# First version of a two-layer gated recurrence in raw Bass: chunked projections on TensorE, per-step gates on five hand-synchronised engines

A Trainium2 kernel in raw Bass, reviewed for correctness before it was run.

## The reference

~~~python
import numpy as np
import jax
import jax.numpy as jnp
def _softmax(x, axis=-1):
    return jax.nn.softmax(x, axis=axis)
def _gelu(x):
    return jax.nn.gelu(x, approximate=True)
def _silu(x):
    return jax.nn.silu(x)
def _sigmoid(x):
    return jax.nn.sigmoid(x)
def _layernorm(x, axis=-1, eps=1e-05):
    m = jnp.mean(x, axis=axis, keepdims=True)
    v = jnp.var(x, axis=axis, keepdims=True)
    return (x - m) / jnp.sqrt(v + eps)
def _scatter_add(tgt, idx, src, axis=0):
    return tgt.at[idx].add(src)
def _segment_sum(src, seg, n):
    return jax.ops.segment_sum(src, seg, n)
kernel_name = 'mk_cond_resid_d2_seqx_r2_667f55'
def setup_inputs(seed: int=0):
    np.random.seed(seed)
    _w = jnp.asarray
    def _rec_inputs():
        import jax
        import jax.numpy as jnp
        _rk = jax.random.key(seed)
        x = 0.0001044 + 1 * jax.random.normal(jax.random.fold_in(_rk, 1), (2, 2048, 512), jnp.float32)
        _lenS = 2048 - jax.random.randint(jax.random.fold_in(_rk, 7), (2,), 0, max(1, 2048 // 4) + 1, jnp.int32)
        _lenS2 = 2048 - jax.random.randint(jax.random.fold_in(_rk, 8), (2,), 0, max(1, 2048 // 4) + 1, jnp.int32)
        cond_1024 = 0.00141218 + 0.997886 * jax.random.normal(jax.random.fold_in(_rk, 11), (2, 512), jnp.float32)
        return (x, cond_1024)
    x, cond_1024 = _rec_inputs()
    def _L0_cond_setup():
        import jax, jax.numpy as jnp
        import numpy as np
        B, T, C = (64, 256, 512)
        key = jax.random.key(seed)
        ks = jax.random.split(key, 17)
        s_in = 1.0 / np.sqrt(C)
        def lin(kw, kb, fan_in):
            s = 1.0 / np.sqrt(fan_in)
            W = jax.random.uniform(kw, (C, fan_in), jnp.float32, -s, s)
            b = jax.random.uniform(kb, (C,), jnp.float32, -s, s)
            return (W, b)
        Wxz, bxz = lin(ks[0], ks[1], C)
        Whz, bhz = lin(ks[2], ks[3], C)
        Wxr, bxr = lin(ks[4], ks[5], C)
        Whr, bhr = lin(ks[6], ks[7], C)
        Wxh, bxh = lin(ks[8], ks[9], C)
        Whh, bhh = lin(ks[10], ks[11], C)
        Whq, bhq = lin(ks[12], ks[13], C)
        X = jax.random.normal(ks[14], (B, T, C), jnp.float32)
        h0 = jax.random.normal(ks[15], (B, C), jnp.float32)
        return {'X': X, 'h0': h0, 'Wxz': Wxz, 'bxz': bxz, 'Whz': Whz, 'bhz': bhz, 'Wxr': Wxr, 'bxr': bxr, 'Whr': Whr, 'bhr': bhr, 'Wxh': Wxh, 'bxh': bxh, 'Whh': Whh, 'bhh': bhh, 'Whq': Whq, 'bhq': bhq}
    _L0_cond_all = _L0_cond_setup()
    _L0_cond_in = {k: v for k, v in _L0_cond_all.items() if k in ('Wxz', 'bxz', 'Whz', 'bhz', 'Wxr', 'bxr', 'Whr', 'bhr', 'Wxh', 'bxh', 'Whh', 'bhh', 'Whq', 'bhq')}
    del _L0_cond_all
    def _L1_cond_setup():
        import jax, jax.numpy as jnp
        import numpy as np
        INPUT_DIM = 512
        LATENT_DIM = 512
        key = jax.random.key(seed)
        ks = jax.random.split(key, 8)
        B, T = (64, 256)
        concat_dim = INPUT_DIM + LATENT_DIM
        s = lambda fan_in: 1.0 / np.sqrt(fan_in)
        return {'x': jax.random.normal(ks[0], (B, T, INPUT_DIM), dtype=jnp.float32), 'h0': jax.random.normal(ks[1], (B, LATENT_DIM), dtype=jnp.float32), 'w_W': jax.random.uniform(ks[2], (concat_dim, 2 * LATENT_DIM), jnp.float32, -s(concat_dim), s(concat_dim)), 'w_b': jax.random.uniform(ks[3], (2 * LATENT_DIM,), jnp.float32, -s(concat_dim), s(concat_dim)), 'wx_W': jax.random.uniform(ks[4], (INPUT_DIM, LATENT_DIM), jnp.float32, -s(INPUT_DIM), s(INPUT_DIM)), 'wx_b': jax.random.uniform(ks[5], (LATENT_DIM,), jnp.float32, -s(INPUT_DIM), s(INPUT_DIM)), 'wh_W': jax.random.uniform(ks[6], (LATENT_DIM, LATENT_DIM), jnp.float32, -s(LATENT_DIM), s(LATENT_DIM)), 'wh_b': jax.random.uniform(ks[7], (LATENT_DIM,), jnp.float32, -s(LATENT_DIM), s(LATENT_DIM))}
    _L1_cond_all = _L1_cond_setup()
    _L1_cond_in = {k: v for k, v in _L1_cond_all.items() if k in ('w_W', 'w_b', 'wx_W', 'wx_b', 'wh_W', 'wh_b')}
    del _L1_cond_all
    return {'x': x, 'cond_1024': cond_1024, 'L0_cond_Wxz': _L0_cond_in['Wxz'], 'L0_cond_bxz': _L0_cond_in['bxz'], 'L0_cond_Whz': _L0_cond_in['Whz'], 'L0_cond_bhz': _L0_cond_in['bhz'], 'L0_cond_Wxr': _L0_cond_in['Wxr'], 'L0_cond_bxr': _L0_cond_in['bxr'], 'L0_cond_Whr': _L0_cond_in['Whr'], 'L0_cond_bhr': _L0_cond_in['bhr'], 'L0_cond_Wxh': _L0_cond_in['Wxh'], 'L0_cond_bxh': _L0_cond_in['bxh'], 'L0_cond_Whh': _L0_cond_in['Whh'], 'L0_cond_bhh': _L0_cond_in['bhh'], 'L0_cond_Whq': _L0_cond_in['Whq'], 'L0_cond_bhq': _L0_cond_in['bhq'], 'L1_cond_w_W': _L1_cond_in['w_W'], 'L1_cond_w_b': _L1_cond_in['w_b'], 'L1_cond_wx_W': _L1_cond_in['wx_W'], 'L1_cond_wx_b': _L1_cond_in['wx_b'], 'L1_cond_wh_W': _L1_cond_in['wh_W'], 'L1_cond_wh_b': _L1_cond_in['wh_b']}
def reference(x, cond_1024, L0_cond_Wxz, L0_cond_bxz, L0_cond_Whz, L0_cond_bhz, L0_cond_Wxr, L0_cond_bxr, L0_cond_Whr, L0_cond_bhr, L0_cond_Wxh, L0_cond_bxh, L0_cond_Whh, L0_cond_bhh, L0_cond_Whq, L0_cond_bhq, L1_cond_w_W, L1_cond_w_b, L1_cond_wx_W, L1_cond_wx_b, L1_cond_wh_W, L1_cond_wh_b):
    import jax
    import jax.numpy as jnp
    def _L0_cond_ref(X, h0, Wxz, bxz, Whz, bhz, Wxr, bxr, Whr, bhr, Wxh, bxh, Whh, bhh, Whq, bhq):
        import jax, jax.numpy as jnp
        import numpy as np
        B, T, C = (64, 256, 512)
        Xz = jnp.einsum('btc,hc->tbh', X, Wxz) + bxz
        Xr = jnp.einsum('btc,hc->tbh', X, Wxr) + bxr
        Xh = jnp.einsum('btc,hc->tbh', X, Wxh) + bxh
        def step(H, xs):
            xz, xr, xh = xs
            Z = jax.nn.sigmoid(xz + H @ Whz.T + bhz)
            R = jax.nn.sigmoid(xr + H @ Whr.T + bhr)
            H_tilda = jnp.tanh(xh + R * H @ Whh.T + bhh)
            H_new = Z * H + (1.0 - Z) * H_tilda
            Y = H_new @ Whq.T + bhq
            return (H_new, Y)
        _, Ys = jax.lax.scan(step, h0, (Xz, Xr, Xh))
        return jnp.transpose(Ys, (1, 0, 2))
    def _L1_cond_ref(x, h0, w_W, w_b, wx_W, wx_b, wh_W, wh_b):
        import jax, jax.numpy as jnp
        import numpy as np
        INPUT_DIM = 512
        LATENT_DIM = 512
        xT = jnp.swapaxes(x, 0, 1)
        def step(h, x_t):
            fused = jax.nn.sigmoid(jnp.concatenate([x_t, h], axis=-1) @ w_W + w_b)
            hidden_state, output_state = jnp.split(fused, 2, axis=-1)
            memory_state = x_t @ wx_W + wx_b + hidden_state * (h @ wh_W + wh_b)
            h_new = output_state * h + (1.0 - output_state) * jnp.tanh(memory_state)
            return (h_new, h_new)
        _, hs = jax.lax.scan(step, h0, xT)
        return jnp.swapaxes(hs, 0, 1)
    x = x + _L0_cond_ref(x, cond_1024, L0_cond_Wxz, L0_cond_bxz, L0_cond_Whz, L0_cond_bhz, L0_cond_Wxr, L0_cond_bxr, L0_cond_Whr, L0_cond_bhr, L0_cond_Wxh, L0_cond_bxh, L0_cond_Whh, L0_cond_bhh, L0_cond_Whq, L0_cond_bhq)
    x = x + _L1_cond_ref(x, cond_1024, L1_cond_w_W, L1_cond_w_b, L1_cond_wx_W, L1_cond_wx_b, L1_cond_wh_W, L1_cond_wh_b)
    return x
_drawn_inputs = setup_inputs
def setup_inputs(seed=0):
    import zlib
    import numpy as np
    out = dict(_drawn_inputs(seed))
    spreads = {}
    factors = {'cond_1024': 3.557,
     'L0_cond_bxz': 24.041,
     'L0_cond_Whz': 4.227,
     'L0_cond_bhz': 26.163,
     'L0_cond_Wxr': 8.0,
     'L0_cond_bxr': 200.0,
     'L0_cond_Whr': 8.0,
     'L0_cond_bhr': 200.0,
     'L0_cond_bxh': 4.403,
     'L0_cond_bhh': 4.351,
     'L1_cond_w_b': 25.599,
     'L1_cond_wx_b': 2.814,
     'L1_cond_wh_b': 5.718}
    for name, (base, spread) in spreads.items():
        noise = np.random.default_rng([zlib.crc32(name.encode()), seed]).standard_normal(out[name].shape)
        drawn = base * np.exp(spread * noise) if base else spread * noise
        out[name] = jnp.asarray(drawn.astype(out[name].dtype))
    for name, factor in factors.items():
        out[name] = (out[name] * factor).astype(out[name].dtype)
    return out
~~~

## The kernel

A first version; none has passed the check yet.

The kernel runs the two residual recurrent layers as a software pipeline over 64 chunks of 32 time steps, with layer 1 one chunk behind layer 0. Input projections and the layer-0 output projection are done per chunk as dense matmuls. Each step's recurrent products land as two rows in each of four PSUM quadrants, and a 32×32 VectorE transpose turns them back to the feature-on-partition layout. All five engines are ordered by hand with counting semaphores whose targets come from the loop indices, and chunk loads and stores overlap the steps.

~~~python
import numpy as np
from contextlib import ExitStack
import concourse.bass as bass
from concourse import mybir
P = 128
Q = 32
G = P // Q
def gated_recurrences(nc: bass.Bass, x_t, h_init, w_rz, w_h, w_fow, w_x0, w_y, w_x1, bias, out_t):
    fp32 = mybir.dt.float32
    ALU = mybir.AluOpType
    ACT = mybir.ActivationFunctionType
    CHUNKS, _, J, TS, B = x_t.shape
    JB = J * B
    N = TS * B
    UNROLL = 4
    assert TS % UNROLL == 0 and CHUNKS >= 2
    ctx = ExitStack()
    with ctx:
        def sb(name, shape):
            return ctx.enter_context(nc.sbuf_tensor(name, shape, fp32))
        def ps(name, shape):
            return ctx.enter_context(nc.psum_tensor(name, shape, fp32))
        def sem(name):
            return ctx.enter_context(nc.semaphore(name))
        wrz = sb("wrz", [P, J, G, 2 * P])
        wh = sb("wh", [P, J, G, P])
        wfow = sb("wfow", [P, J, G, 3 * P])
        wx0 = sb("wx0", [P, J, 3, J, P])
        wy = sb("wy", [P, J, 1, J, P])
        wx1 = sb("wx1", [P, J, 3, J, P])
        biases = sb("biases", [P, 11, J])
        bias0 = sb("bias0", [P, 3, J])
        hidden_bias = sb("hidden_bias", [P, J, B])
        x_in = sb("x_in", [P, J, N])
        x_res = sb("x_res", [P, J, N])
        x1 = sb("x1", [P, J, N])
        h0_seq = sb("h0_seq", [P, J, N])
        result = sb("result", [P, J, N])
        proj0 = sb("proj0", [P, TS, 3 * JB])
        proj1 = sb("proj1", [P, TS, 3 * JB])
        h0 = sb("h0", [P, J, B])
        rz_t = sb("rz_t", [P, 2 * P])
        h_t = sb("h_t", [P, P])
        r_pre = sb("r_pre", [P, J, B])
        z_pre = sb("z_pre", [P, J, B])
        h_pre = sb("h_pre", [P, J, B])
        r = sb("r", [P, J, B])
        z = sb("z", [P, J, B])
        z_not = sb("z_not", [P, J, B])
        rh = sb("rh", [P, J, B])
        cand0 = sb("cand0", [P, J, B])
        kept0 = sb("kept0", [P, J, B])
        new0 = sb("new0", [P, J, B])
        h1 = sb("h1", [P, J, B])
        fow_t = sb("fow_t", [P, 3 * P])
        fo_pre = sb("fo_pre", [P, 2 * J, B])
        fo = sb("fo", [P, 2 * J, B])
        o_not = sb("o_not", [P, J, B])
        hid = sb("hid", [P, J, B])
        gated = sb("gated", [P, J, B])
        mem = sb("mem", [P, J, B])
        cand1 = sb("cand1", [P, J, B])
        kept1 = sb("kept1", [P, J, B])
        new1 = sb("new1", [P, J, B])
        bank_rz = ps("bank_rz", [P, 512])
        bank_h = ps("bank_h", [P, 512])
        bank_fow = ps("bank_fow", [P, 512])
        bank_chunk = [ps(f"bank_chunk{n}", [P, 512]) for n in range(5)]
        weights_in = sem("weights_in")
        consts_in = sem("consts_in")
        x_in_loaded = sem("x_in_loaded")
        x_res_loaded = sem("x_res_loaded")
        x_in_used = sem("x_in_used")
        out_stored = sem("out_stored")
        setup = sem("setup")
        y_mm, x1_ready = sem("y_mm"), sem("x1_ready")
        p0_mm, p0_ready = sem("p0_mm"), sem("p0_ready")
        p1_mm, p1_ready = sem("p1_mm"), sem("p1_ready")
        rz_mm, h_mm = sem("rz_mm"), sem("h_mm")
        r_turned, r_summed, r_done = sem("r_turned"), sem("r_summed"), sem("r_done")
        z_turned, z_summed, z_done = sem("z_turned"), sem("z_summed"), sem("z_done")
        rh_done = sem("rh_done")
        h_turned, h_summed, cand0_done = sem("h_turned"), sem("h_summed"), sem("cand0_done")
        kept0_done, new0_done, h0_done = sem("kept0_done"), sem("new0_done"), sem("h0_done")
        h0_kept = sem("h0_kept")
        fow_mm, fow_turned, fo_summed = sem("fow_mm"), sem("fow_turned"), sem("fo_summed")
        fo_done, o_not_done = sem("fo_done"), sem("o_not_done")
        hid_done, gated_done, mem_done = sem("hid_done"), sem("gated_done"), sem("mem_done")
        cand1_done, kept1_done, new1_done = sem("cand1_done"), sem("kept1_done"), sem("new1_done")
        h1_done, result_done = sem("h1_done"), sem("result_done")
        WEIGHTS = [(wx0, w_x0), (wrz, w_rz), (wh, w_h), (wy, w_y), (wx1, w_x1), (wfow, w_fow)]
        block = ctx.enter_context(nc.Block())
        def steps(eng, layer0, layer1, body):
            with eng.Fori(0, TS // UNROLL) as i:
                for u in range(UNROLL):
                    t = i * UNROLL + u
                    body(t, *(None if c is None else eng.snap(c * TS + t) for c in (layer0, layer1)))
        def turned(t, first, count):
            return t[:, first * Q:(first + count) * Q].rearrange("p (j c) -> p j c", c=Q)[:, :, 0:B]
        def columns(t, step):
            return t[:, :, bass.ds(step * B, B)]
        def proj(t, step, first, count):
            return t[:, bass.ds(step, 1), first * JB:(first + count) * JB].rearrange("p a (j b) -> p (a j) b", b=B)
        @block.sync
        def _(eng):
            eng.dma_start(x_in[:], x_t[0].rearrange("p j t b -> p j (t b)")).then_inc(x_in_loaded, 16)
            eng.dma_start(biases[:], bias).then_inc(consts_in, 16)
            eng.dma_start(h0[:], h_init).then_inc(consts_in, 16)
            eng.dma_start(h1[:], h_init).then_inc(consts_in, 16)
            for to, of in WEIGHTS:
                eng.dma_start(to[:], of).then_inc(weights_in, 16)
            def next_in(c):
                eng.wait_ge(x_in_used, c + 1)
                eng.dma_start(x_in[:], x_t[bass.ds(c + 1, 1)].rearrange("a p j t b -> p (a j) (t b)")).then_inc(x_in_loaded, 16)
            def next_res(c):
                eng.wait_ge(x1_ready, c * 1)
                eng.dma_start(x_res[:], x_t[bass.ds(c, 1)].rearrange("a p j t b -> p (a j) (t b)")).then_inc(x_res_loaded, 16)
            def store(c):
                eng.wait_ge(result_done, (c + 1) * TS)
                eng.dma_start(out_t[bass.ds(c, 1)].rearrange("a p j t b -> p (a j) (t b)"), result[:]).then_inc(out_stored, 16)
            next_in(0)
            eng.dma_start(x_res[:], x_t[0].rearrange("p j t b -> p j (t b)")).then_inc(x_res_loaded, 16)
            with eng.Fori(1, CHUNKS - 1) as c:
                next_in(c)
                next_res(c)
                store(c - 1)
            next_res(CHUNKS - 1)
            store(CHUNKS - 2)
            store(CHUNKS - 1)
            eng.wait_ge(out_stored, 16 * CHUNKS)
        @block.tensor
        def _(eng):
            def chunk_product(w, m, of, bank):
                for j in range(J):
                    for k in range(J):
                        last = nc.tensor.matmul(bank[:, j * N:(j + 1) * N], w[:, k, m, j, :], of[:, k, :],
                                                start=(k == 0), stop=(k == J - 1))
                return last
            def y_product(c):
                eng.wait_ge(h0_kept, (c + 1) * TS)
                chunk_product(wy, 0, h0_seq, bank_chunk[0]).then_inc(y_mm, 1)
            def proj0_products(c):
                eng.wait_ge(x_in_loaded, (c + 1) * 16)
                for m in range(3):
                    last = chunk_product(wx0, m, x_in, bank_chunk[1 + m]).then_inc(p0_mm, 1)
                nc.tensor.nop().then_inc(x_in_used, 1)
            def proj1_products(c):
                eng.wait_ge(x1_ready, c + 1)
                for m in range(3):
                    if m == 2:
                        eng.wait_ge(p0_ready, 3 * c + 4)
                    chunk_product(wx1, m, x1, bank_chunk[(4, 0, 1)[m]]).then_inc(p1_mm, 1)
            def recurrent(w, state, bank, n, ks):
                for k in ks:
                    for g in range(G):
                        last = nc.tensor.matmul(bank[Q * g:Q * g + B, 0:n], state[:, k, :], w[:, k, g, :],
                                                start=(k == 0), stop=(k == J - 1), skip_group_check=True)
                return last
            def step(t, s0, s1):
                if s0 is not None:
                    eng.wait_ge(h0_done, s0)
                    recurrent(wrz, h0, bank_rz, 2 * P, range(J)).then_inc(rz_mm, 1)
                if s1 is not None:
                    eng.wait_ge(h1_done, s1)
                    recurrent(wfow, h1, bank_fow, 3 * P, range(J // 2))
                if s0 is not None:
                    eng.wait_ge(rh_done, s0 + 1)
                    recurrent(wh, rh, bank_h, P, range(J)).then_inc(h_mm, 1)
                if s1 is not None:
                    recurrent(wfow, h1, bank_fow, 3 * P, range(J // 2, J)).then_inc(fow_mm, 1)
            eng.wait_ge(weights_in, 16 * len(WEIGHTS))
            eng.wait_ge(consts_in, 48)
            eng.wait_ge(setup, 3)
            proj0_products(0)
            steps(eng, 0, None, step)
            with eng.Fori(1, CHUNKS) as c:
                y_product(c - 1)
                proj0_products(c)
                proj1_products(c - 1)
                steps(eng, c, c - 1, step)
            y_product(CHUNKS - 1)
            eng.wait_ge(x1_ready, CHUNKS)
            for m in range(3):
                chunk_product(wx1, m, x1, bank_chunk[(4, 0, 1)[m]]).then_inc(p1_mm, 1)
            steps(eng, None, CHUNKS - 1, step)
        @block.scalar
        def _(eng):
            def step(t, s0, s1):
                if s0 is not None:
                    eng.wait_ge(r_summed, s0 + 1)
                    nc.scalar.activation(r[:], r_pre[:], ACT.Sigmoid).then_inc(r_done, 1)
                    eng.wait_ge(z_summed, s0 + 1)
                    nc.scalar.activation(z[:], z_pre[:], ACT.Sigmoid)
                    nc.scalar.activation(z_not[:], z_pre[:], ACT.Sigmoid, scale=-1.0).then_inc(z_done, 1)
                    eng.wait_ge(h_summed, s0 + 1)
                    nc.scalar.activation(cand0[:], h_pre[:], ACT.Tanh).then_inc(cand0_done, 1)
                if s1 is not None:
                    eng.wait_ge(fo_summed, s1 + 1)
                    nc.scalar.activation(fo[:], fo_pre[:], ACT.Sigmoid).then_inc(fo_done, 1)
                    nc.scalar.activation(o_not[:], fo_pre[:, J:2 * J, :], ACT.Sigmoid, scale=-1.0).then_inc(o_not_done, 1)
                    eng.wait_ge(mem_done, s1 + 1)
                    nc.scalar.activation(cand1[:], mem[:], ACT.Tanh).then_inc(cand1_done, 1)
            steps(eng, 0, None, step)
            with eng.Fori(1, CHUNKS) as c:
                steps(eng, c, c - 1, step)
            steps(eng, None, CHUNKS - 1, step)
        @block.vector
        def _(eng):
            def spread(column, name_j):
                return column.unsqueeze(2).to_broadcast([P, J, name_j])
            def set_up():
                for n, bank in enumerate((bank_rz, bank_h, bank_fow)):
                    nc.vector.memset(bank[:], 0.0).then_inc(setup, 1)
                eng.wait_ge(consts_in, 48)
                nc.vector.tensor_tensor(bias0[:], biases[:, 0:3, :], biases[:, 3:6, :], ALU.add)
                for b in range(B):
                    nc.vector.tensor_copy(hidden_bias[:, :, b], biases[:, 10, :])
                nc.vector.nop().then_inc(setup, 1)
                eng.wait_ge(setup, 4)
            def into_steps(t, m, bank, column):
                for b in range(B):
                    to = t[:, :, m * JB:(m + 1) * JB].rearrange("p t (j b) -> p b j t", b=B)[:, b]
                    of = bank[:, 0:J * N].rearrange("p (j t b) -> p b j t", j=J, b=B)[:, b]
                    last = nc.vector.tensor_tensor(to, of, column.unsqueeze(2).to_broadcast([P, J, TS]), ALU.add)
                return last
            def make_x1(c):
                eng.wait_ge(y_mm, c + 1)
                eng.wait_ge(x_res_loaded, (c + 1) * 16)
                for j in range(J):
                    last = nc.vector.scalar_tensor_tensor(out=x1[:, j, :], in0=bank_chunk[0][:, j * N:(j + 1) * N],
                                                          scalar=biases[:, 6, j:j + 1], in1=x_res[:, j, :],
                                                          op0=ALU.add, op1=ALU.add)
                last.then_inc(x1_ready, 1)
            def take_proj0(c):
                for m in range(3):
                    eng.wait_ge(p0_mm, 3 * c + m + 1)
                    into_steps(proj0, m, bank_chunk[1 + m], bias0[:, m, :]).then_inc(p0_ready, 1)
            def take_proj1(c):
                for m in range(3):
                    eng.wait_ge(p1_mm, 3 * c + m + 1)
                    into_steps(proj1, m, bank_chunk[(4, 0, 1)[m]], biases[:, 7 + m, :]).then_inc(p1_ready, 1)
            def step(t, s0, s1):
                if s0 is not None:
                    eng.wait_ge(rz_mm, s0 + 1)
                    nc.vector.transpose(rz_t[:, 0:P], bank_rz[:, 0:P]).then_inc(r_turned, 1)
                    eng.wait_ge(r_turned, s0 + 1)
                    nc.vector.tensor_tensor(r_pre[:], turned(rz_t, 0, J), proj(proj0, t, 0, 1), ALU.add).then_inc(r_summed, 1)
                    nc.vector.transpose(rz_t[:, P:2 * P], bank_rz[:, P:2 * P]).then_inc(z_turned, 1)
                    eng.wait_ge(r_done, s0 + 1)
                    nc.vector.tensor_tensor(rh[:], r[:], h0[:], ALU.mult).then_inc(rh_done, 1)
                    eng.wait_ge(z_turned, s0 + 1)
                    nc.vector.tensor_tensor(z_pre[:], turned(rz_t, J, J), proj(proj0, t, 1, 1), ALU.add).then_inc(z_summed, 1)
                    eng.wait_ge(z_done, s0 + 1)
                    nc.vector.tensor_tensor(kept0[:], z[:], h0[:], ALU.mult).then_inc(kept0_done, 1)
                    eng.wait_ge(h_mm, s0 + 1)
                    nc.vector.transpose(h_t[:], bank_h[:, 0:P]).then_inc(h_turned, 1)
                    eng.wait_ge(h_turned, s0 + 1)
                    nc.vector.tensor_tensor(h_pre[:], turned(h_t, 0, J), proj(proj0, t, 2, 1), ALU.add).then_inc(h_summed, 1)
                    eng.wait_ge(cand0_done, s0 + 1)
                    nc.vector.tensor_tensor(new0[:], z_not[:], cand0[:], ALU.mult).then_inc(new0_done, 1)
                    eng.wait_ge(new0_done, s0 + 1)
                    eng.wait_ge(kept0_done, s0 + 1)
                    eng.wait_ge(h0_kept, s0)
                    nc.vector.tensor_tensor(h0[:], new0[:], kept0[:], ALU.add).then_inc(h0_done, 1)
                if s1 is not None:
                    eng.wait_ge(fow_mm, s1 + 1)
                    nc.vector.transpose(fow_t[:], bank_fow[:, 0:3 * P]).then_inc(fow_turned, 1)
                    eng.wait_ge(fow_turned, s1 + 1)
                    nc.vector.tensor_tensor(fo_pre[:], turned(fow_t, 0, 2 * J), proj(proj1, t, 0, 2), ALU.add).then_inc(fo_summed, 1)
                    nc.vector.tensor_tensor(hid[:], turned(fow_t, 2 * J, J), hidden_bias[:], ALU.add).then_inc(hid_done, 1)
                    eng.wait_ge(hid_done, s1 + 1)
                    eng.wait_ge(fo_done, s1 + 1)
                    nc.vector.tensor_tensor(gated[:], fo[:, 0:J, :], hid[:], ALU.mult).then_inc(gated_done, 1)
                    eng.wait_ge(gated_done, s1 + 1)
                    nc.vector.tensor_tensor(mem[:], gated[:], proj(proj1, t, 2, 1), ALU.add).then_inc(mem_done, 1)
                    nc.vector.tensor_tensor(kept1[:], fo[:, J:2 * J, :], h1[:], ALU.mult).then_inc(kept1_done, 1)
                    eng.wait_ge(o_not_done, s1 + 1)
                    eng.wait_ge(cand1_done, s1 + 1)
                    nc.vector.tensor_tensor(new1[:], o_not[:], cand1[:], ALU.mult).then_inc(new1_done, 1)
                    eng.wait_ge(new1_done, s1 + 1)
                    eng.wait_ge(kept1_done, s1 + 1)
                    eng.wait_ge(result_done, s1)
                    nc.vector.tensor_tensor(h1[:], new1[:], kept1[:], ALU.add).then_inc(h1_done, 1)
            set_up()
            take_proj0(0)
            eng.wait_ge(p0_ready, 3)
            steps(eng, 0, None, step)
            with eng.Fori(1, CHUNKS) as c:
                eng.wait_ge(result_done, (c - 1) * TS)
                make_x1(c - 1)
                take_proj0(c)
                take_proj1(c - 1)
                eng.wait_ge(p0_ready, 3 * c + 3)
                eng.wait_ge(p1_ready, 3 * c)
                eng.wait_ge(setup, 4)
                steps(eng, c, c - 1, step)
            eng.wait_ge(result_done, (CHUNKS - 1) * TS)
            make_x1(CHUNKS - 1)
            take_proj1(CHUNKS - 1)
            eng.wait_ge(p1_ready, 3 * CHUNKS)
            steps(eng, None, CHUNKS - 1, step)
        @block.gpsimd
        def _(eng):
            def step(t, s0, s1):
                if s0 is not None:
                    eng.wait_ge(h0_done, s0 + 1)
                    nc.gpsimd.tensor_copy(columns(h0_seq, t), h0[:]).then_inc(h0_kept, 1)
                if s1 is not None:
                    eng.wait_ge(h1_done, s1 + 1)
                    nc.gpsimd.tensor_tensor(columns(result, t), columns(x1, t), h1[:], ALU.add).then_inc(result_done, 1)
            steps(eng, 0, None, step)
            with eng.Fori(1, CHUNKS) as c:
                eng.wait_ge(y_mm, c)
                eng.wait_ge(out_stored, (c - 1) * 16)
                eng.wait_ge(consts_in, 48)
                steps(eng, c, c - 1, step)
            eng.wait_ge(out_stored, (CHUNKS - 1) * 16)
            steps(eng, None, CHUNKS - 1, step)
TS = 32
def kernel(x, cond_1024, L0_cond_Wxz, L0_cond_bxz, L0_cond_Whz, L0_cond_bhz, L0_cond_Wxr, L0_cond_bxr,
           L0_cond_Whr, L0_cond_bhr, L0_cond_Wxh, L0_cond_bxh, L0_cond_Whh, L0_cond_bhh, L0_cond_Whq,
           L0_cond_bhq, L1_cond_w_W, L1_cond_w_b, L1_cond_wx_W, L1_cond_wx_b, L1_cond_wh_W, L1_cond_wh_b):
    import concourse.bacc as bacc
    from concourse.bass_utils import run_bass_kernel_spmd
    x = np.asarray(x)
    Bt, T, C = x.shape
    J = C // P
    def features(a, axis):
        a = np.moveaxis(np.asarray(a), axis, 0)
        rest = a.shape[1:]
        a = a.reshape(G, J, Q, *rest).swapaxes(1, 2).reshape(P, J, *rest)
        return a
    def streamed(*mats):
        rows = [features(m, 0).reshape(P, J, G, P) for m in mats]
        return np.ascontiguousarray(np.concatenate(rows, axis=3))
    def stationary(*mats):
        out = []
        for m in mats:
            a = features(m, 0)
            a = features(a, 2)
            out.append(a.transpose(2, 3, 1, 0))
        return np.ascontiguousarray(np.stack(out, axis=2))
    w_W, w_b = np.asarray(L1_cond_w_W), np.asarray(L1_cond_w_b)
    t = [np.asarray(m).T for m in (L0_cond_Whr, L0_cond_Whz, L0_cond_Whh, L0_cond_Wxr, L0_cond_Wxz, L0_cond_Wxh, L0_cond_Whq)]
    bias = [L0_cond_bxr, L0_cond_bxz, L0_cond_bxh, L0_cond_bhr, L0_cond_bhz, L0_cond_bhh, L0_cond_bhq,
            w_b[:C], w_b[C:], L1_cond_wx_b, L1_cond_wh_b]
    arrays = {
        "x_t": np.ascontiguousarray(features(x, 2).reshape(P, J, Bt, T // TS, TS).transpose(3, 0, 1, 4, 2)),
        "h_init": np.ascontiguousarray(features(cond_1024, 1)),
        "w_rz": streamed(t[0], t[1]),
        "w_h": streamed(t[2]),
        "w_fow": streamed(w_W[C:, :C], w_W[C:, C:], np.asarray(L1_cond_wh_W)),
        "w_x0": stationary(t[3], t[4], t[5]),
        "w_y": stationary(t[6]),
        "w_x1": stationary(w_W[:C, :C], w_W[:C, C:], np.asarray(L1_cond_wx_W)),
        "bias": np.ascontiguousarray(np.stack([features(b, 0) for b in bias], axis=1)),
    }
    nc = bacc.Bacc("TRN2", target_bir_lowering=False, num_devices=1)
    args = [nc.dram_tensor(n, a.shape, mybir.dt.from_np(a.dtype), kind="ExternalInput").ap() for n, a in arrays.items()]
    out = nc.dram_tensor("out_t", arrays["x_t"].shape, mybir.dt.float32, kind="ExternalOutput").ap()
    gated_recurrences(nc, *args, out)
    r = run_bass_kernel_spmd(nc, [arrays], core_ids=[0])
    got = r.results[0]["out_t"]
    got = got.transpose(4, 0, 3, 1, 2).reshape(Bt, T, G, Q, J)
    return np.ascontiguousarray(got.transpose(0, 1, 2, 4, 3).reshape(Bt, T, C))
~~~

## The check

The check is the build for the chip, then a run in the instruction-level simulator with its race detector on. The run must end, and the outputs must be finite and agree with the reference within bounds. The ways it can end:

A. it passes
B. a data race: two accesses to the same memory (SBUF, PSUM or DRAM) that nothing orders, a PSUM bank conflict among them
C. a semaphore race: a wait that different increments can meet, or an increment or clear that is not ordered with a wait and can change what the wait sees
D. deadlock or hang: instructions wait on each other for ever, whether the build finds the cycle, the simulator stops, or the run times out
E. NaN or inf turns up in an output or on the way
F. wrong values: finite, but they differ from the reference by more than the check allows
G. a read of memory that was never written or still holds another tile's data, or an access out of bounds
H. the build refuses the kernel: no space, an operand or instruction that the hardware rules do not allow, or a check of the builder such as low-precision accumulation
I. the chip stops the program with an error

## The review, before the run

**Sizes.** J=4, B=2, N=64, CHUNKS=64. Weights take 104 KiB per partition and the rest under 20 KiB, so SBUF fits. PSUM uses 3+5 = 8 banks, all of them. There are 42 semaphores.

**Layouts, safe.** `features` puts feature g·128+j·32+q on partition 32g+q, column j. `streamed`, `stationary` and the blockwise transpose plus `turned` agree with it. `R * H @ Whh.T` parses as (R·H)@Whh.T, which `rh` matches. `sigmoid(-z)` serves as 1−z.

**PSUM, safe.**
- The recurrent groups sit one per quadrant, so each `start` clears only its own quadrant. The three banks are memset first, so the full transpose reads written memory.
- Bank 0 is reused by proj1 m=1 after `x1_ready`.
- Bank 1 is reused after `p0_ready >= 3c+4`. With the argument c−1 that is 3c+1, the first increment of `take_proj0(c)`.
- `y_product` waits `h0_kept >= (c+1)*TS`, which transitively follows the earlier `take_proj1`.

**Step loop, safe.**
- The h0 overwrite waits `h0_kept >= s0`, and PE's read is covered by `rz_mm`.
- The h1 overwrite waits `result_done >= s1`, and PE's read is covered by `fow_mm`.
- r, z, fo and cand are rewritten only after a later VectorE sum has signalled.
- VectorE read-after-write pairs in the step have explicit waits.

**Chunk counts, safe.** x_in loads are 1+1+62 = 64, x_res loads 1+62+1 = 64, stores 62+2 = 64. `x_res` reload waits `x1_ready >= c`. `result` reuse waits `out_stored >= (c-1)*16`. `x1` reuse waits `result_done`. No cycle was found between SP, PE, VectorE and GpSimd.

**Least trusted: the two increments on a nop.** The Trainium skill's PSUM page says a nop is handled by the sequencer, which waits only until earlier instructions are dispatched. Its increment is therefore not a completion signal, and it should go on the producing instruction or on a drain.

1. `nc.tensor.nop().then_inc(x_in_used, 1)` follows 3·16 = 48 matmuls that read `x_in`.
   - The TensorE queue is 64 deep, so the nop can fire with many of them pending.
   - SP then passes `eng.wait_ge(x_in_used, c + 1)` and overwrites `x_in` by DMA. Nothing else in `next_in` orders that write after the reads.
   - The third product already carries `then_inc(p0_mm, 1)`, a true completion count of 3c+3, but SP does not wait on it. `last` is assigned there and never used.
   - The exposure starts with the first chunk, in `next_in(0)`.

2. `nc.vector.nop().then_inc(setup, 1)` is meant to cover `bias0` and `hidden_bias`.
   - `take_proj0(0)` reads `bias0`, and of the waits between, only `eng.wait_ge(setup, 4)` is meant to cover the sum. The skill's VectorE page says same-engine program order does not make such a read safe.
   - `hidden_bias` is covered later by the `p0_ready` waits.
   - The nop also shares `setup` with three memsets. PE's `eng.wait_ge(setup, 3)` could in principle be met by two memsets and the nop, which would be a semaphore race.

If the simulator retires a nop in order behind its engine's work, both places are harmless and the kernel probably passes.

**Smaller doubts.**
- Matmul output at partition 96 without an explicit tile position, `rearrange` merging a size-1 `a` with `j`, and a [128, 384] VectorE transpose could each meet a builder check.
- Several places signal only on the last of a run of instructions. This relies on in-order completion within an engine.
- Numerics are fp32 throughout and the state updates are convex mixtures, so drift should be small.

Chances: A 33, B 35, C 11, D 4, E 1, F 4, G 2, H 9, I 1.

Forecast: B

## The result

The version failed with a semaphore race.

~~~text
SemaphoreRace: PE (I-108) waits for semaphore $106 setup >= 3, which can be met by DVE (I-1037) (incremented it to 1), DVE (I-1038) (incremented it to 2), DVE (I-1039) (incremented it to 3) and also by DVE (I-1037) (incremented it to 1), DVE (I-1038) (incremented it to 2), DVE (I-1044) (incremented it to 4): on hardware the wait may pass after either.
~~~

## The repair

A later version passed the same check. Against the failing version:

~~~diff
--- before.py
+++ after.py
@@ -70,9 +70,8 @@
         consts_in = sem("consts_in")
         x_in_loaded = sem("x_in_loaded")
         x_res_loaded = sem("x_res_loaded")
-        x_in_used = sem("x_in_used")
         out_stored = sem("out_stored")
-        setup = sem("setup")
+        banks_cleared, biases_made = sem("banks_cleared"), sem("biases_made")
         y_mm, x1_ready = sem("y_mm"), sem("x1_ready")
         p0_mm, p0_ready = sem("p0_mm"), sem("p0_ready")
         p1_mm, p1_ready = sem("p1_mm"), sem("p1_ready")
@@ -90,9 +89,11 @@
         h1_done, result_done = sem("h1_done"), sem("result_done")
         WEIGHTS = [(wx0, w_x0), (wrz, w_rz), (wh, w_h), (wy, w_y), (wx1, w_x1), (wfow, w_fow)]
         block = ctx.enter_context(nc.Block())
-        def steps(eng, layer0, layer1, body):
+        def steps(eng, layer0, layer1, body, needs=()):
             with eng.Fori(0, TS // UNROLL) as i:
                 for u in range(UNROLL):
+                    for semaphore, count in needs if u == 0 else ():
+                        eng.wait_ge(semaphore, count)
                     t = i * UNROLL + u
                     body(t, *(None if c is None else eng.snap(c * TS + t) for c in (layer0, layer1)))
         def turned(t, first, count):
@@ -110,7 +111,7 @@
             for to, of in WEIGHTS:
                 eng.dma_start(to[:], of).then_inc(weights_in, 16)
             def next_in(c):
-                eng.wait_ge(x_in_used, c + 1)
+                eng.wait_ge(p0_mm, 3 * (c + 1))
                 eng.dma_start(x_in[:], x_t[bass.ds(c + 1, 1)].rearrange("a p j t b -> p (a j) (t b)")).then_inc(x_in_loaded, 16)
             def next_res(c):
                 eng.wait_ge(x1_ready, c * 1)
@@ -142,8 +143,7 @@
             def proj0_products(c):
                 eng.wait_ge(x_in_loaded, (c + 1) * 16)
                 for m in range(3):
-                    last = chunk_product(wx0, m, x_in, bank_chunk[1 + m]).then_inc(p0_mm, 1)
-                nc.tensor.nop().then_inc(x_in_used, 1)
+                    chunk_product(wx0, m, x_in, bank_chunk[1 + m]).then_inc(p0_mm, 1)
             def proj1_products(c):
                 eng.wait_ge(x1_ready, c + 1)
                 for m in range(3):
@@ -170,7 +170,7 @@
                     recurrent(wfow, h1, bank_fow, 3 * P, range(J // 2, J)).then_inc(fow_mm, 1)
             eng.wait_ge(weights_in, 16 * len(WEIGHTS))
             eng.wait_ge(consts_in, 48)
-            eng.wait_ge(setup, 3)
+            eng.wait_ge(banks_cleared, 3)
             proj0_products(0)
             steps(eng, 0, None, step)
             with eng.Fori(1, CHUNKS) as c:
@@ -210,13 +210,12 @@
                 return column.unsqueeze(2).to_broadcast([P, J, name_j])
             def set_up():
                 for n, bank in enumerate((bank_rz, bank_h, bank_fow)):
-                    nc.vector.memset(bank[:], 0.0).then_inc(setup, 1)
+                    nc.vector.memset(bank[:], 0.0).then_inc(banks_cleared, 1)
                 eng.wait_ge(consts_in, 48)
-                nc.vector.tensor_tensor(bias0[:], biases[:, 0:3, :], biases[:, 3:6, :], ALU.add)
+                nc.vector.tensor_tensor(bias0[:], biases[:, 0:3, :], biases[:, 3:6, :], ALU.add).then_inc(biases_made, 1)
                 for b in range(B):
-                    nc.vector.tensor_copy(hidden_bias[:, :, b], biases[:, 10, :])
-                nc.vector.nop().then_inc(setup, 1)
-                eng.wait_ge(setup, 4)
+                    nc.vector.tensor_copy(hidden_bias[:, :, b], biases[:, 10, :]).then_inc(biases_made, 1)
+                eng.wait_ge(biases_made, 1 + B)
             def into_steps(t, m, bank, column):
                 for b in range(B):
                     to = t[:, :, m * JB:(m + 1) * JB].rearrange("p t (j b) -> p b j t", b=B)[:, b]
@@ -290,10 +289,7 @@
                 make_x1(c - 1)
                 take_proj0(c)
                 take_proj1(c - 1)
-                eng.wait_ge(p0_ready, 3 * c + 3)
-                eng.wait_ge(p1_ready, 3 * c)
-                eng.wait_ge(setup, 4)
-                steps(eng, c, c - 1, step)
+                steps(eng, c, c - 1, step, [(p0_ready, 3 * c + 3), (p1_ready, 3 * c)])
             eng.wait_ge(result_done, (CHUNKS - 1) * TS)
             make_x1(CHUNKS - 1)
             take_proj1(CHUNKS - 1)
@@ -310,10 +306,7 @@
                     nc.gpsimd.tensor_tensor(columns(result, t), columns(x1, t), h1[:], ALU.add).then_inc(result_done, 1)
             steps(eng, 0, None, step)
             with eng.Fori(1, CHUNKS) as c:
-                eng.wait_ge(y_mm, c)
-                eng.wait_ge(out_stored, (c - 1) * 16)
-                eng.wait_ge(consts_in, 48)
-                steps(eng, c, c - 1, step)
+                steps(eng, c, c - 1, step, [(y_mm, c), (out_stored, (c - 1) * 16)])
             eng.wait_ge(out_stored, (CHUNKS - 1) * 16)
             steps(eng, None, CHUNKS - 1, step)
 TS = 32
~~~

## Which parts matter

Each of these was run through the same check:

- only the part of the repair at lines 93 to 96 (from `def steps(eng, layer0, layer1, body):`) of the failing version: failed with a semaphore race, as before
- only the part of the repair at lines 113 to 146 (from `eng.wait_ge(x_in_used, c + 1)`) of the failing version: failed with a semaphore race, as before

## Why

**The fault.** The semaphore `setup` gets four increments, all issued from VectorE in `set_up`. Three come from the loop line `nc.vector.memset(bank[:], 0.0).then_inc(setup, 1)`. The fourth comes from `nc.vector.nop().then_inc(setup, 1)`. TensorE waits in its prologue with `eng.wait_ge(setup, 3)`, which is one below the total. That wait is meant to say "the three banks are cleared".

**How the message comes about.** The four increments fit I-1037, I-1038, I-1039 and I-1044. If `eng.wait_ge(consts_in, 48)`, the `bias0` sum and the two copies into `hidden_bias` (B = 2) take one number each, they fill I-1040 to I-1043. I-1044 is then the nop, and it is also the only increment that can be the fourth.

The intended way to reach 3 is 1037, 1038, 1039. The checker's second way is 1037, 1038, 1044: the nop counts while the third memset, the one of `bank_fow`, has not finished. The Trainium skill's PSUM page explains why that order is possible. A nop is handled by the sequencer, which waits only for earlier instructions to be dispatched, so its increment is not ordered behind their completion. The `consts_in` wait before it concerns DMAs and says nothing about the memsets.

Sharing one semaphore is not enough on its own to cause the report. The passing version still has a wait below the total on a semaphore that VectorE alone raises: `eng.wait_ge(p0_ready, 3 * c + 4)` in `proj1_products`. Those increments all ride on engine instructions. The visible difference at `setup` is the increment on a nop, mixed into a count that is awaited below its total.

**What removes it.** The repair splits `setup` into two semaphores.
- `banks_cleared` is raised only by the three memsets, and TensorE waits for 3, the whole count. No other set of increments can meet that wait.
- `biases_made` is raised by the `bias0` sum and by each `hidden_bias` copy. VectorE waits for `1 + B` = 3, again the whole count. The nop is gone.

This is a cure, not a silencing: each increment now marks the completion of the instruction whose result the waiter needs. The declaration, the TensorE wait and the body of `set_up` belong together. With `setup` gone, `eng.wait_ge(setup, 4)` in the chunk loop had to be renamed or dropped; the repair drops it, and `set_up` already waits for the whole of `biases_made` on the same engine.

**What does not remove it.**
- The change to `steps` alone failed as before. That part only adds a parameter with an empty default, so on its own it changes no instruction.
- Replacing `x_in_used` by `p0_mm` alone also failed as before. It leaves `setup` untouched.

**Not settled.**
- The split of `setup` was not run alone, so it is not shown that it suffices.
- With `setup` cured, the `x_in_used` nop might have been reported next. By the same skill page its increment may come before the matmuls have read `x_in`.
- Whether the waits moved into the step loop through `needs` were needed for the pass is not shown either.
- Keeping one semaphore and moving the fourth increment from the nop to the last `hidden_bias` copy is a smaller change that might pass. Not run.

## On a chip

By the skill's account of nops the early pass is not ruled out on a chip, but harm from this particular wait looks unlikely: the memset left open is that of `bank_fow`, and TensorE first writes that bank after `y_product(0)` has waited for 32 layer-0 steps, whose VectorE work comes behind the memset. This rests on the skill page and the code, and on VectorE finishing its instructions in order; nothing shown ran on a chip.

## The review in hindsight

The review found the cause and then chose another letter. It wrote that the wait "could in principle be met by two memsets and the nop, which would be a semaphore race", which is the tool's message almost exactly. It still gave C 11 and B 35.

The step that went wrong was ranking `x_in_used` first, with the semaphore race at `setup` as an afterthought introduced by "in principle". Which of the two a check meets first was not examined. In the TensorE block `eng.wait_ge(setup, 3)` stands before `proj0_products(0)`, which issues the first `x_in_used` nop, so the `setup` wait comes earlier in that engine's program. Both suspicions also rested on the same premise, that a nop may count early. Once that premise was granted, a wait for 3 out of 4 mixed increments was already a case of C.

The check of banks, chunk counts and step-loop waits is not contradicted by any run shown.

## What to carry to other kernels

For every semaphore, list all its increments and compare each wait value with the total; a wait below the total needs every further increment ordered behind the ones it is meant to count. Without a wait or a drain before it that covers that work, an increment on a nop is not ordered behind the completion of its engine's earlier work, so put it on the instruction whose result is awaited, or on a drain. Give separate events separate semaphores, so that each wait can ask for the whole count. When two faults share one premise, ask which one the program reaches first.
